# A change to a kernel

A Trainium2 kernel in raw Bass. Each change is traced through the code before it is run; then its result is given, and at the end why.

## The inputs

The reference program's inputs, by name, type and shape:

~~~text
x: float32 [100000, 96]
src: int32 [50000]
dst: int32 [50000]
edge_attr_32: float32 [50000, 32]
edge_attr_96: float32 [50000, 96]
L0_gnn_mW1: float32 [128, 96]
L0_gnn_mb1: float32 [96]
L0_gnn_mW2: float32 [96, 96]
L0_gnn_mb2: float32 [96]
L0_gnn_gW1: float32 [128, 96]
L0_gnn_gb1: float32 [96]
L0_gnn_gW2: float32 [96, 1]
L0_gnn_gb2: float32 [1]
L0_gnn_uW1: float32 [192, 96]
L0_gnn_ub1: float32 [96]
L0_gnn_uW2: float32 [96, 96]
L0_gnn_ub2: float32 [96]
L0_gnn_ln_g: float32 [96]
L0_gnn_ln_b: float32 [96]
L1_gnn_Wm1: float32 [192, 96]
L1_gnn_bm1: float32 [96]
L1_gnn_Wm2: float32 [96, 96]
L1_gnn_bm2: float32 [96]
L1_gnn_Wu1: float32 [192, 96]
L1_gnn_bu1: float32 [96]
L1_gnn_Wu2: float32 [96, 96]
L1_gnn_bu2: float32 [96]
L2_gnn_W: float32 [96, 96]
L2_gnn_b: float32 [96]
L3_gnn_W0: float32 [96, 96]
L3_gnn_b0: float32 [96]
L3_gnn_W1: float32 [96, 96]
L3_gnn_b1: float32 [96]
L3_gnn_W2: float32 [96, 96]
L3_gnn_b2: float32 [96]
~~~

## The kernel

This version passes the check below. Parts that the changes do not touch are left out, as marked.

~~~python
from contextlib import ExitStack
import concourse.bass as bass
from concourse import mybir
F32 = mybir.dt.float32
F16 = mybir.dt.float16
I32 = mybir.dt.int32
ALU = mybir.AluOpType
ACT = mybir.ActivationFunctionType
P = 128
D = 96
DA = 32
N = 100000
E = 50000
G = 4
GE = G * P
EG = 98
ET = EG * G
E_PAD = EG * GE
NG = (N + GE - 1) // GE
# ... lines 20 to 24 left out
EPS = 1e-5
# ... lines 26 to 29 left out
ROOT = 12
# ... lines 31 to 33 left out
    def __init__(self, sem, base=0):
        self.sem, self.base = sem, base
def need(eng, count, value):
    sem, base = (count.sem, count.base) if isinstance(count, Count) else (count, 0)
    if not isinstance(value, int) or value > 0:
        eng.wait_ge(sem, value + base)
class Group:
    def __init__(self, turn, c):
        self.turn, self.c = turn, c
        self.j = c if turn is None else turn * UNROLL + c
    def shift(self, by):
        return Group(self.turn, self.c + by)
    def at(self, slots):
        return self.c % slots
    def use(self, slots):
        return self.c // slots if self.turn is None else self.turn * (UNROLL // slots) + self.c // slots
def landed(g, slots, dmas=1):
    return 16 * dmas * (g.use(slots) + 1)
def freed(g, slots, dmas=1):
    return 16 * dmas * g.use(slots)
def ended(n, slots, s, dmas=1):
    return 16 * dmas * ((n - s + slots - 1) // slots)
def rounds(n, stages):
    return n + max(stage[1] for stage in stages)
def pipelined(eng, n, stages):
    most = max(stage[1] for stage in stages)
    last = max([n + most] + [stage[2] for stage in stages if len(stage) > 2])
    first = (most + 2 * UNROLL - 1) // UNROLL * UNROLL
    turns = (n - 1 - first) // UNROLL
    def step(g):
        for stage, lag, *always in stages:
            if g.turn is not None or (always and g.c < always[0]) or (not always and 0 <= g.c - lag < n):
                stage(g.shift(-lag))
    for i in range(first):
        step(Group(None, i))
    with eng.Fori(0, turns) as turn:
        for c in range(UNROLL):
            step(Group(turn, first + c))
    for i in range(first + turns * UNROLL, last):
        step(Group(None, i))
def build(nc, a, out):
    with ExitStack() as ctx:
        def sb(name, shape, dt=F32):
            return ctx.enter_context(nc.sbuf_tensor(name, shape, dt))
# ... lines 78 to 84 left out
        t1 = dram("t1", (E_PAD + N, D))
        t2 = dram("t2", (E_PAD + N + E_PAD, D))
# ... lines 87 to 89 left out
        before = sb("before", [HI, HI])
# ... lines 91 to 107 left out
        rows = sb("rows", [P, 5, D])
# ... lines 109 to 136 left out
        idx = sb("idx", [P, 6, 2, G], I32)
        idx_out = sb("idx_out", [P, 3, G], I32)
        got = sb("got", [P, 3, 2, GI, 2])
        xs = sb("xs", [P, 6, G, D])
        xd = sb("xd", [P, 6, G, D])
        hs = sb("hs", [P, 3, G, P])
        hd = sb("hd", [P, 6, G, D])
# ... lines 144 to 149 stand in the diff
        res = sb("res", [P, 2, 3 * G])
        root1 = sb("root1", [P, 3 * G])
        rstd = sb("rstd", [P, 3, 3, G])
        nmr = sb("nmr", [P, 3, 3, G])
        scaled = sb("scaled", [P, 3, 2, G])
        neg_half = sb("neg_half", [P, 1])
# ... lines 156 to 163 left out
        msg = sb("msg", [P, 2, G, D + 1])
        same = sb("same", [P, 3, G, P])
# ... lines 166 to 172 left out
        xb = sb("xb", [P, 3, G, D])
        dego = xb[0:HI, :, :, :].rearrange("p s c d -> p (s c d)")[:, 0:LO]
        xn = sb("xn", [P, 6, G, D])
        blk = xn[0:LB, 0:4, :, :].rearrange("p s c d -> p (s c d)").rearrange("p (k b e) -> p k b e", k=3, b=4)
        xo = sb("xo", [P, 3, G, D])
        oo = sb("oo", [P, 3, G, D])
        bank = [ctx.enter_context(nc.psum_tensor(f"bank{i}", [P, 512], F32)) for i in range(8)]
# ... lines 180 to 196 left out
        pool_turn = sem("pool_turn")
# ... lines 198 to 204 left out
        def Phase(tag, n, counts, slots, own=(), after=None):
            made = {}
            for name in counts:
                made[name] = Count(sem(f"{tag}_{name}")) if after is None else \
                    Count(after[name].sem, after[name].base + after["n"] * after["counts"][name])
            for name, (many, dmas) in slots.items():
                made[name] = []
                for s in range(many):
                    if after is None:
                        made[name].append(Count(sem(f"{tag}_{name}{s}")))
                        continue
                    extra = 16 if name == "attr" and s == (EG - 1) % many else 0
                    last = after[name][s]
                    base = last.base + ended(after["n"], many, s, after["slots"][name][1]) + extra
                    made[name].append(Count(last.sem, base))
            for name in own:
                made[name] = Count(sem(f"{tag}_{name}"))
            return dict(made, n=n, counts=counts, slots=slots)
        dn = Phase("dense", NG, dict(norm=1, mom=2, t1=1, r1=1, z1=1, g1=1, u1=1, upd=7, t2=1, r2=1, z2=1, g2=1,
# ... lines 224 to 242 stand in the diff
            return g.turn is None and g.c == n - 1
        def node_view(t, first):
            return t[bass.ds(first, GE), :].rearrange("(p c) d -> p c d", c=G)
# ... lines 246 to 248 left out
        def attr_landed(g):
            both = 16 * (attr_dmas_last - 1) if g.turn is None and g.c == EG - 1 else 0
# ... lines 251 to 253 left out
        def _(sp):
# ... lines 255 to 290 left out
            for c, k in ((c1, 2), (c2, 3)):
                sp.dma_start(c[E_PAD:E_PAD + 1, :], rows[0:1, k, :]).then_inc(rows_ready, 16)
# ... lines 293 to 296 left out
            def dense_load(g):
                need(sp, dn["upd"], 7 * (g.j - 5))
                sp.sem_inc(sp_turn, 1)
                need(sp, dn["xb"], g.j - 5)
                sp.sem_inc(sp_turn, 1)
                sp.dma_start(xd[:, g.at(6), :, :], node_view(a["x"], node_start(g.j))).then_inc(dn["x_in"][g.at(6)].sem, 16)
            def dense_store_x1(g):
# ... lines 304 to 307 left out
                sp.sem_inc(sp_turn, 1)
                sp.dma_start(node_view(t1, node_start(g.j) + E_PAD), xn[:, g.at(6), :, :])\
                    .then_inc(dn["x1_out"][g.at(6)].sem, 16)
            def dense_store_x2(g):
                need(sp, dn["fin"], g.j + 1)
                sp.sem_inc(sp_turn, 1)
                need(sp, dn["oo"], g.j + 1)
                if is_last_group(g, NG):
                    before = g.shift(-1)
                    need(sp, dn["x2_out"][before.at(3)], landed(before, 3))
                    need(sp, dn["o_out"][before.at(3)], landed(before, 3))
                sp.sem_inc(sp_turn, 1)
                sp.dma_start(node_view(t2, node_start(g.j) + E_PAD), xo[:, g.at(3), :, :])\
# ... lines 321 to 327 stand in the diff
                    s = g.at(3)
                    if ph is e0:
                        need(sp, ph["tr"], g.j - 2)
                        sp.sem_inc(sp_turn, 1)
                    else:
                        need(sp, ph["msg"], g.j - 2)
                        sp.sem_inc(sp_turn, 1)
                    need(sp, ph["same"], 2 * (g.j - 2))
                    sp.sem_inc(sp_turn, 1)
                    first = g.j * GE
                    if is_last_group(g, EG):
                        full = (E - first) // P
                        rest = E - first - full * P
                        sp.dma_start(into[:, s, 0:full, :], attr[first:first + full * P, :]
                                     .rearrange("(c p) d -> p c d", p=P)).then_inc(ph["attr"][s].sem, 16)
                        sp.dma_start(into[0:rest, s, full, :], attr[E - rest:E, :]).then_inc(ph["attr"][s].sem, 16)
                    else:
                        sp.dma_start(into[:, s, :, :], edge_view(attr, first)).then_inc(ph["attr"][s].sem, 16)
                    sp.dma_start(dst_row[:, s, :], dstp[bass.ds(first, GE + 1)].partition_broadcast(P))\
                        .then_inc(ph["dst"][s].sem, 16)
                def edge_store(g):
# ... lines 349 to 358 stand in the diff
                    for s in range(3):
                        need(sp, source["x_out"][s], ended(EG, 3, s))
                if k == 0:
                    need(sp, e1["upd"], EG)
                def conv_load(g):
                    need(sp, ph["same"], 2 * (g.j - 2))
                    if k in (0, 3):
                        sp.sem_inc(sp_turn, 1)
                        need(sp, ph["upd"], 2 * (g.j - 5))
                    sp.sem_inc(sp_turn, 1)
                    sp.dma_start(dst_row[:, g.at(3), :], dstp[bass.ds(g.j * GE, GE + 1)].partition_broadcast(P))\
                        .then_inc(ph["dst"][g.at(3)].sem, 16)
                    if k in (0, 3):
                        first = g.j * GE + (E_PAD + N if k == 3 else 0)
                        sp.dma_start(xd[:, g.at(6), :, :], edge_view(t2, first)).then_inc(ph["res"][g.at(6)].sem, 16)
                def conv_store(g):
                    need(sp, ph["upd"], 2 * (g.j + 1))
                    sp.sem_inc(sp_turn, 1)
                    t, first = ((t2, E_PAD + N), (c1, 0), (c2, 0))[k]
# ... lines 378 to 384 stand in the diff
                need(sp, conv[3]["scattered"][s], ended(EG, 3, s, G))
                need(sp, dn["o_out"][s], ended(NG, 3, s))
            sp.wait_ge(rows_ready, 32)
        @block.gpsimd
        def _(pool):
# ... lines 390 to 403 left out
            def root(into, of, done):
# ... lines 405 to 412 left out
            def info_gather(g):
                need(pool, dn["kept"], g.j - 2)
                need(pool, dn["idx"], g.j + 1)
                pool.sem_inc(pool_turn, 1)
# ... lines 417 to 420 left out
            def wide(row):
                return row.unsqueeze(1).broadcast_to([P, G, D])
            def dense_xb(g):
                need(pool, dn["x_in"][g.at(6)], landed(g, 6))
                need(pool, dn["upd"], 7 * (g.j - 2))
                pool.sem_inc(pool_turn, 1)
                nc.gpsimd.tensor_tensor(xb[:, g.at(3), :, :], xd[:, g.at(6), :, :], wide(rows[:, 1, :]), ALU.add)\
                    .then_inc(dn["xb"].sem, 1)
            def dense_oo(g):
                need(pool, dn["fin"], g.j + 1)
                need(pool, dn["o_out"][g.at(3)], freed(g, 3))
                pool.sem_inc(pool_turn, 1)
                nc.gpsimd.tensor_tensor(oo[:, g.at(3), :, :], xo[:, g.at(3), :, :], wide(relu_b2[:]), ALU.add)\
                    .then_inc(dn["oo"].sem, 1)
            pipelined(pool, NG, [(dense_xb, 1), (info_gather, 0), (dense_oo, 6)])
            for ph, t in ((e0, a["x"]), (e1, t1)):
                if ph is e1:
                    for s in range(6):
                        need(pool, dn["x1_out"][s], ended(NG, 6, s))
                    for s in range(3):
# ... lines 441 to 456 stand in the diff
                    if k == 0:
                        need(pool, dn["x2_out"][s], ended(NG, 3, s))
                    need(pool, before_ph["x_out"][s], ended(EG, 3, s))
                    if k == 3:
                        need(pool, dn["o_out"][s], ended(NG, 3, s))
                if k == 0:
                    need(pool, e1["norm"], EG)
# ... lines 464 to 466 left out
                def conv_gather(g):
                    need(pool, ph["h"], g.j - 5)
                    need(pool, ph["idx"], g.j + 1)
                    pool.sem_inc(pool_turn, 1)
                    for c in range(G):
                        gather(xs[:, g.at(6), c, :], t[:, :], idx[:, g.at(6), 0, c:c + 1], ph["xs"][g.at(6)])
                def scatter(g):
                    need(pool, ph["upd"], 2 * (g.j + 1))
                    pool.sem_inc(pool_turn, 1)
                    for c in range(G):
                        nc.gpsimd.indirect_dma_start(
# ... lines 478 to 484 stand in the diff
        @block.scalar
        def _(act):
            act.wait_ge(weights_in, 16 * n_weights[0])
            def normed(into, x, b, q):
                for c in range(G):
                    ins = nc.scalar.activation(into[:, c, :], x[:, c, :], ACT.Relu, bias=nmr[:, b, q, c:c + 1],
                                               scale=rstd[:, b, q, c:c + 1])
                return ins
            def norm1(g):
                need(act, dn["root"], ROOT * (g.j + 1))
                need(act, dn["upd"], 7 * (g.j - 3) + 1)
                normed(hd[:, g.at(3), :, :], xd[:, g.at(6), :, :], g.at(3), 0).then_inc(dn["norm"].sem, 1)
            def norm2(g):
                need(act, dn["root"], ROOT * (g.j + 3 + 1))
                need(act, dn["t2"], g.j - 2)
                normed(hs[:, g.at(3), :, 0:D], xn[:, g.at(6), :, :], g.shift(3).at(3), 2).then_inc(dn["norm2"].sem, 1)
# ... lines 501 to 520 left out
            for ph in (e0, e1):
                first = ph is e0
                def norms(g):
# ... lines 524 to 529 left out
                    normed(hd[:, g.at(6), :, :], xd[:, g.at(6), :, :], b, 1).then_inc(ph["norm"].sem, 1)
                def evac(g):
# ... lines 532 to 536 left out
                def hidden(g):
# ... lines 538 to 546 left out
                def message(g):
                    mg = tok(bank[4], D + 1)
                    need(act, ph["tok"], g.j + 1)
                    nc.scalar.activation(gate[:, g.at(2), 0, :], mg[:, :, D], ACT.Tanh, scale=0.5)\
                        .then_inc(ph["msg"].sem, 1)
                    need(act, ph["msg"], 3 * g.j + 1)
                    nc.scalar.activation(gate[:, g.at(2), 1, :], gate[:, g.at(2), 0, :], ACT.Copy, scale=0.5, bias=0.5)\
                        .then_inc(ph["msg"].sem, 1)
                    need(act, ph["seg"], g.j - 1)
                    need(act, ph["msg"], 3 * g.j + 2)
                    for c in range(G):
                        ins = nc.scalar.activation(msg[:, g.at(2), c, 0:D], mg[:, c, 0:D], ACT.Copy,
                                                   scale=gate[:, g.at(2), 1, c:c + 1])
                    ins.then_inc(ph["msg"].sem, 1)
                def update_act(g):
                    need(act, ph["z"], g.j + 1)
# ... lines 563 to 575 stand in the diff
                        need(act, ph["scaled"], g.j + 1)
                    else:
                        need(act, ph["xs"][g.at(6)], landed(g, 6, G))
                    for c in range(G):
                        if k == 1:
                            ins = nc.scalar.activation(msg[:, g.at(2), c, 0:D], xs[:, g.at(6), c, :], ACT.Relu,
                                                       bias=scaled[:, b, 1, c:c + 1], scale=scaled[:, b, 0, c:c + 1])
                        else:
                            ins = nc.scalar.activation(msg[:, g.at(2), c, 0:D], xs[:, g.at(6), c, :], ACT.Relu,
                                                       scale=now[:, g.at(6), 0, c:c + 1])
# ... lines 586 to 592 stand in the diff
            pe.wait_ge(consts, 7)
            for k in range(3):
                pe.wait_ge(blk_f, k + 1)
                if k >= 1:
# ... lines 597 to 613 left out
            def products(into, w, x, done):
                nc.tensor.matmul(into, w, x, start=True, stop=True).then_inc(done.sem, 1)
            def tr1(g):
# ... lines 617 to 620 left out
                ins.then_inc(dn["t1"].sem, 1)
# ... lines 622 to 632 left out
            def tr2(g):
# ... lines 634 to 637 left out
                ins.then_inc(dn["t2"].sem, 1)
# ... lines 639 to 654 left out
            for ph in (e0, e1):
                first = ph is e0
                def tr(g):
# ... lines 658 to 666 left out
                    ins.then_inc(ph["tr"].sem, 1)
                def hid(g):
# ... lines 669 to 673 left out
                    else:
                        nc.tensor.matmul(bank[2][0:D, :], wm1[:, 0, :], hsT[0:D, g.at(2), :], start=True, stop=False)
                        nc.tensor.matmul(bank[2][0:D, :], wm1[:, 1, :], hdT[:, g.at(3), :], start=False, stop=True)\
                            .then_inc(ph["hid"].sem, 1)
                def tokens(g):
# ... lines 679 to 688 left out
                def seg(g):
# ... lines 690 to 695 left out
                    ins.then_inc(ph["seg"].sem, 1)
                def upd_z(g):
# ... lines 698 to 703 left out
                def upd_u(g):
                    need(pe, ph["g"], g.j + 1)
                    need(pe, ph["upd"], 5 * (g.j - 1) + 1 if first else g.j)
                    for c in range(G):
# ... lines 708 to 714 stand in the diff
                def seg(g):
                    need(pe, ph["h"], g.j + 1)
                    need(pe, ph["same"], 2 * (g.j + 1))
                    need(pe, ph["agg"], G * (g.j - 1))
                    for c in range(G):
                        ins = nc.tensor.matmul(bank[g.at(2)][0:m, c * P:(c + 1) * P], msg[:, g.at(2), c, 0:m],
                                               same[:, g.at(3), c, :], start=True, stop=True)
                    ins.then_inc(ph["seg"].sem, 1)
                def apply_w(g):
                    need(pe, ph["agg"], G * (g.j + 1))
                    need(pe, ph["upd"], 2 * (g.j - 1))
                    for c in range(G):
# ... lines 727 to 733 stand in the diff
            nc.vector.memset(st_s[:], NO_NODE).then_inc(pad_set, 1)
            nc.vector.memset(st_d[:], NO_NODE).then_inc(pad_set, 1)
            nc.vector.memset(edge_pad[:], NO_EDGE).then_inc(pad_set, 1)
            nc.vector.memset(neg_half[:], -0.5)
# ... lines 738 to 768 left out
            nc.vector.tensor_tensor(is_last[:], is_last[:], in_tab[:], ALU.mult).then_inc(col_step, 1)
# ... lines 770 to 773 left out
            nc.vector.tensor_tensor(out_at[:], out_at[:], is_last[:], ALU.mult).then_inc(col_step, 1)
            dve.wait_ge(col_step, 6)
            nc.vector.tensor_scalar(out_at[:], out_at[:], FAR, None, ALU.add).then_inc(col_step, 1)
            dve.wait_ge(col_step, 7)
            def one_hot(g):
                need(dve, counted, g.j - 1)
                dve.sem_inc(dve_turn, 1)
# ... lines 781 to 793 left out
            nc.vector.tensor_tensor_scan(cum[:], has[:], degi[:], 0.0, ALU.mult, ALU.add).then_inc(table_step, 1)
# ... lines 795 to 798 left out
            nc.vector.tensor_scalar(cum[:], cum[:], off[:, 0:1], -1.0, ALU.add, ALU.add).then_inc(table_step, 1)
# ... lines 800 to 802 left out
            nc.vector.tensor_tensor(cum[:], cum[:], has[:], ALU.mult).then_inc(table_step, 1)
            dve.wait_ge(table_step, 6)
            nc.vector.tensor_tensor(info[:, :, 0], cum[:], home[:], ALU.add).then_inc(table_step, 1)
            dve.wait_ge(weights_in, 16 * n_weights[0])
            nc.vector.tensor_scalar(relu_b2[:], rows[:, 4, :], 0.0, None, ALU.max).then_inc(idx_step, 1)
            def moments(x, into, q, step, at):
                for c in range(G):
                    ins = nc.vector.bn_stats(stats[:, q, c, :], x[:, c, :])
                ins.then_inc(step.sem, 1)
                need(dve, step, at + 1)
                dve.sem_inc(dve_turn, 1)
                for c in range(G):
                    ins = nc.vector.bn_aggr(into[:, c, :], stats[:, q, c, :])
                ins.then_inc(step.sem, 1)
                need(dve, step, at + 2)
                dve.sem_inc(dve_turn, 1)
            def roots_of(ph, readers):
                def roots(g):
                    b, at = g.at(3), ROOT * g.j
                    for count, value in readers(g):
                        need(dve, count, value)
                    v = nc.vector
                    v.tensor_scalar(var[:], mv[:, b, :, :, 1].rearrange("p q c -> p (q c)"), EPS, None, ALU.add)\
                        .then_inc(ph["root"].sem, 1)
                    need(dve, ph["root"], at + 1)
                    v.tensor_single_scalar(half[:], var[:].bitcast(I32), 1, ALU.arith_shift_right)\
                        .then_inc(ph["root"].sem, 1)
                    need(dve, ph["root"], at + 2)
                    v.tensor_scalar(guess[:].bitcast(I32), half[:], -1.0, GUESS, ALU.mult, ALU.add)\
                        .then_inc(ph["root"].sem, 1)
                    need(dve, ph["root"], at + 3)
                    v.tensor_tensor(sq[:, 0, :], guess[:], guess[:], ALU.mult).then_inc(ph["root"].sem, 1)
                    need(dve, ph["root"], at + 4)
                    v.tensor_tensor(res[:, 0, :], sq[:, 0, :], var[:], ALU.mult).then_inc(ph["root"].sem, 1)
                    need(dve, ph["root"], at + 5)
                    v.scalar_tensor_tensor(out=root1[:], in0=res[:, 0, :], scalar=-NEWTON, in1=guess[:],
                                           op0=ALU.add, op1=ALU.mult).then_inc(ph["root"].sem, 1)
                    need(dve, ph["root"], at + 6)
                    v.tensor_tensor(sq[:, 1, :], root1[:], root1[:], ALU.mult).then_inc(ph["root"].sem, 1)
                    need(dve, ph["root"], at + 7)
                    v.tensor_tensor(res[:, 1, :], sq[:, 1, :], var[:], ALU.mult).then_inc(ph["root"].sem, 1)
                    need(dve, ph["root"], at + 8)
                    v.tensor_scalar(sq[:, 0, :], res[:, 1, :], CUBE[0], CUBE[1], ALU.mult, ALU.add)\
                        .then_inc(ph["root"].sem, 1)
                    need(dve, ph["root"], at + 9)
                    v.tensor_tensor(sq[:, 1, :], sq[:, 0, :], res[:, 1, :], ALU.mult).then_inc(ph["root"].sem, 1)
                    need(dve, ph["root"], at + 10)
                    r = rstd[:, b, :, :].rearrange("p q c -> p (q c)")
                    v.scalar_tensor_tensor(out=r, in0=sq[:, 1, :], scalar=CUBE[2], in1=root1[:],
                                           op0=ALU.add, op1=ALU.mult).then_inc(ph["root"].sem, 1)
                    need(dve, ph["root"], at + 11)
                    v.scalar_tensor_tensor(out=nmr[:, b, :, :].rearrange("p q c -> p (q c)"),
                                           in0=mv[:, b, :, :, 0].rearrange("p q c -> p (q c)"), scalar=-1.0, in1=r,
                                           op0=ALU.mult, op1=ALU.mult).then_inc(ph["root"].sem, 1)
                return roots
            def wide(row):
                return row.unsqueeze(1).broadcast_to([P, G, D])
            def dense_moments(g):
                need(dve, dn["x_in"][g.at(6)], landed(g, 6))
                dve.sem_inc(dve_turn, 1)
                moments(xd[:, g.at(6), :, :], mv[:, g.at(3), 0, :, :], 0, dn["mom"], 2 * g.j)
            def update_y(ph, g, hd_slot, u_bank, per, b, q):
                nc.vector.tensor_tensor(y[:, g.at(2), :, :], hd[:, hd_slot, :, :], tok(u_bank), ALU.add)\
# ... lines 866 to 872 stand in the diff
                for c in range(G):
                    ins = nc.vector.scalar_tensor_tensor(out=yg[:, g.at(2), c, :], in0=y[:, g.at(2), c, :],
                                                         scalar=mv[:, b, q, c, 0:1], in1=rows[:, 0, :],
                                                         op0=ALU.subtract, op1=ALU.mult)
                ins.then_inc(ph["upd"].sem, 1)
# ... lines 878 to 884 stand in the diff
                need(dve, dn["u1"], g.j + 1)
                dve.sem_inc(dve_turn, 1)
                update_y(dn, g, g.at(3), bank[2 + 4 * g.at(2)], 7, g.shift(2).at(3), 1)
            def dense_x(g):
                need(dve, dn["xb"], g.j + 1)
# ... lines 890 to 896 stand in the diff
                need(dve, dn["u2"], g.j + 1)
                need(dve, dn["x2_out"][g.at(3)], freed(g, 3))
                need(dve, dn["oo"], g.j - 2)
                dve.sem_inc(dve_turn, 1)
                nc.vector.tensor_tensor(xo[:, g.at(3), :, :], xn[:, g.at(6), :, :], tok(bank[5 + 2 * g.at(2)]), ALU.add)\
                    .then_inc(dn["fin"].sem, 1)
            def info_idx(g):
                need(dve, dn["got"][g.at(3)], freed(g, 3, 2 * GI))
                dve.sem_inc(dve_turn, 1)
                nc.vector.tensor_copy(idx[:, g.at(6), 0, 0:GI], src_at[:, bass.ds(g.j * GI, GI)])
                nc.vector.tensor_copy(idx[:, g.at(6), 1, 0:GI], dst_at[:, bass.ds(g.j * GI, GI)])\
                    .then_inc(dn["idx"].sem, 1)
            def info_keep(g):
                need(dve, dn["got"][g.at(3)], landed(g, 3, 2 * GI))
                dve.sem_inc(dve_turn, 1)
# ... lines 912 to 930 left out
            nc.vector.tensor_tensor(row_src3[:], row_src[:], in_tab[:], ALU.add).then_inc(idx_step, 1)
            dve.wait_ge(idx_step, 3)
            def match_of(ph):
                def match(g):
                    s = g.at(3)
                    need(dve, ph["dst"][s], landed(g, 3))
                    need(dve, ph["seg"], g.j - 2)
                    need(dve, ph["agg"], G * (g.j - 2))
                    dve.sem_inc(dve_turn, 1)
                    here = dst_row[:, s, 1:1 + GE].rearrange("p (c e) -> p c e", e=P)
                    nc.vector.tensor_tensor(
                        same[:, s, :, :], here,
                        cols[:, 1, bass.ds(g.j * G, G)].unsqueeze(2).broadcast_to([P, G, P]),
                        ALU.is_equal).then_inc(ph["same"].sem, 1)
                    nc.vector.tensor_tensor(
                        goes_on[:, s, :, :], here,
                        dst_row[:, s, 0:GE].rearrange("p (c e) -> p c e", e=P)[:, :, 0:1].broadcast_to([P, G, P]),
                        ALU.is_equal).then_inc(ph["same"].sem, 1)
                return match
            def sums_of(ph, b, m, done):
                def sums(g):
# ... lines 952 to 956 left out
                    dve.sem_inc(dve_turn, 1)
                    for c in range(G):
# ... lines 959 to 961 left out
                        nc.vector.scalar_tensor_tensor(
                            out=aggT[0:m, s, c * P:(c + 1) * P], in0=goes_on[0:m, s, c, :], scalar=carried,
                            in1=b(g)[0:m, c * P:(c + 1) * P], op0=ALU.mult, op1=ALU.add).then_inc(ph["agg"].sem, 1)
                return sums
            for ph in (e0, e1):
                first = ph is e0
                def take_idx(g):
# ... lines 969 to 971 left out
                    dve.sem_inc(dve_turn, 1)
                    nc.vector.tensor_copy(idx[:, s, 0, :], (src_at if first else row_src)[:, bass.ds(g.j * G, G)])
                    nc.vector.tensor_copy(idx[:, s, 1, :], (dst_at if first else row_dst)[:, bass.ds(g.j * G, G)])\
                        .then_inc(ph["idx"].sem, 1)
                def edge_moments(g):
# ... lines 977 to 979 left out
                    dve.sem_inc(dve_turn, 1)
# ... lines 981 to 983 left out
                    ins.then_inc(ph["mom"].sem, 1)
                    need(dve, ph["mom"], 2 * g.j + 1)
                    dve.sem_inc(dve_turn, 1)
# ... lines 987 to 989 left out
                    ins.then_inc(ph["mom"].sem, 1)
                    need(dve, ph["mom"], 2 * g.j + 2)
                def times_drop(g):
                    need(dve, ph["tok"], g.j + 1)
                    need(dve, ph["attr"][g.at(3)], attr_landed(g))
                    need(dve, ph["seg"], g.j - 1)
                    nc.vector.tensor_tensor(msg[:, g.at(2), :, 0:D], tok(bank[4], D + 1)[:, :, 0:D],
                                            drop[:, g.at(3), :, :], ALU.mult).then_inc(ph["msg"].sem, 1)
# ... lines 998 to 1027 stand in the diff
            for k, ph in enumerate(conv):
                m = D + 1 if k == 0 else D
                where = (row_src, row_src3, row_srcc, row_srcc)[k]
                before_ph = e1 if k == 0 else conv[k - 1]
                for s in range(3):
                    need(dve, before_ph["x_out"][s], ended(EG, 3, s))
                nc.vector.memset(aggT[:, 2, GE - 1:GE], 0.0).then_inc(idx_step, 1)
                dve.wait_ge(idx_step, 5 + k)
                def take_idx(g):
# ... lines 1037 to 1039 left out
                    need(dve, ph["upd"], 2 * (g.j - 5))
                    dve.sem_inc(dve_turn, 1)
                    if k:
                        nc.vector.tensor_copy(now[:, s, 0, :], ns[:, bass.ds(g.j * G, G)])
                        nc.vector.tensor_copy(now[:, s, 1, :], nd[:, bass.ds(g.j * G, G)])
                    nc.vector.tensor_copy(idx[:, s, 0, :], where[:, bass.ds(g.j * G, G)]).then_inc(ph["idx"].sem, 1)
# ... lines 1046 to 1058 stand in the diff
                def finish(g):
                    u = tok(bank[2 + g.at(2)], m)
                    s, o = g.at(6), g.at(3)
                    need(dve, ph["u"], g.j + 1)
                    if k in (0, 3):
                        need(dve, ph["res"][s], landed(g, 6))
# ... lines 1065 to 1068 left out
                    dve.sem_inc(dve_turn, 1)
                    if k == 0:
                        nc.vector.reciprocal(gate[:, g.at(2), 0, :], u[:, :, D])
                        nc.vector.tensor_copy(deg[:, bass.ds(g.j * G, G)], u[:, :, D]).then_inc(ph["upd"].sem, 1)
# ... lines 1073 to 1077 left out
                        ins.then_inc(ph["upd"].sem, 1)
# ... lines 1079 to 1084 left out
                    if k < 3:
                        ins.then_inc(ph["upd"].sem, 2)
                        return
                    ins.then_inc(ph["upd"].sem, 1)
                    nc.vector.tensor_copy(idx_out[:, o, :], out_at[:, bass.ds(g.j * G, G)])
                    need(dve, ph["upd"], 2 * g.j + 1)
                    nc.vector.scalar_tensor_tensor(out=xo[:, o, :, :], in0=y[:, g.at(2), :, :], scalar=0.0,
# ... lines 1092 to 1103 stand in the diff
_INS = ['x', 'src', 'dst', 'edge_attr_32', 'edge_attr_96',
        'L0_gnn_mW1', 'L0_gnn_mb1', 'L0_gnn_mW2', 'L0_gnn_mb2', 'L0_gnn_gW1', 'L0_gnn_gb1', 'L0_gnn_gW2',
        'L0_gnn_gb2', 'L0_gnn_uW1', 'L0_gnn_ub1', 'L0_gnn_uW2', 'L0_gnn_ub2', 'L0_gnn_ln_g', 'L0_gnn_ln_b',
        'L1_gnn_Wm1', 'L1_gnn_bm1', 'L1_gnn_Wm2', 'L1_gnn_bm2', 'L1_gnn_Wu1', 'L1_gnn_bu1', 'L1_gnn_Wu2',
# ... lines 1108 to 1125 left out
~~~

## The check

Each version is built for the chip and then run in the instruction-level simulator with its race detector on. The run must end, and the outputs must be finite and agree with the reference within bounds. A version can fail by a data race, a semaphore race, a deadlock, NaN or inf, wrong values, a read of memory that it has not written, or a refusal by the build. The simulator fills memory that was never written with NaN and refuses most reads of bytes that still belong to an earlier tile.

## Change 1, to the kernel above

~~~diff
--- before.py
+++ after.py
@@ -144,6 +144,7 @@
         stats = sb("stats", [P, 3, G, 6])
         mv = sb("mv", [P, 3, 3, G, 2])
         var = sb("var", [P, 3 * G])
+        mve = sb("mve", [P, 3, G])
         half = sb("half", [P, 3 * G], I32)
         guess = sb("guess", [P, 3 * G])
         sq = sb("sq", [P, 2, 3 * G])
@@ -224,19 +225,18 @@
                                      u2=1, fin=1, norm2=1, xb=1, oo=1, idx=1, kept=1),
                    dict(x_in=(6, 1), x1_out=(6, 1), x2_out=(3, 1), o_out=(3, 1), got=(3, 2 * GI)), ["root"])
         e0 = Phase("edge", EG, dict(idx=1, mom=2, norm=1, same=2, tr=1, trr=1, hid=1, act=1, tok=1, msg=3, seg=1,
-                                    agg=G, z=1, g=1, u=1, upd=5),
+                                    agg=G, z=1, g=1, u=1, upd=5, xb=1),
                    dict(xs=(6, G), xd=(6, G), attr=(3, 1), dst=(3, 1), x_out=(3, 1)), ["root0"])
-        e1 = Phase("edge", EG, dict(e0["counts"], msg=1, upd=1), e0["slots"], ["root1"], after=e0)
+        e1 = Phase("edge", EG, dict(e0["counts"], msg=1, upd=1, xb=0), e0["slots"], ["root1"], after=e0)
         e0["root"], e1["root"] = e0["root0"], e1["root1"]
         conv = []
         for k in range(4):
             conv.append(Phase(
-                "conv", EG, dict(idx=1, mom=2 if k < 2 else 0, scaled=1 if k == 1 else 0, same=2, h=1, seg=1,
+                "conv", EG, dict(idx=1, mom=2 if k < 2 else 0, var=k < 2, std=k < 2, nmr=k < 2, scaled=1 if k == 1 else 0, same=2, h=1, seg=1,
                                  agg=G, u=1, upd=2),
                 dict(xs=(6, G), dst=(3, 1), res=(6, 1 if k in (0, 3) else 0), x_out=(3, 1 if k < 3 else 0),
                      scattered=(3, G if k == 3 else 0)),
-                [f"root{k}"], after=conv[k - 1] if k else None))
-            conv[k]["root"] = conv[k][f"root{k}"]
+                after=conv[k - 1] if k else None))
         def node_start(j):
             return min(j * GE, N - GE) if isinstance(j, int) else j * GE
         def is_last_group(g, n):
@@ -321,7 +321,7 @@
                     .then_inc(dn["x2_out"][g.at(3)].sem, 16)
                 sp.dma_start(node_view(out, node_start(g.j)), oo[:, g.at(3), :, :]).then_inc(dn["o_out"][g.at(3)].sem, 16)
             pipelined(sp, NG, [(dense_load, 0), (dense_store_x1, 5), (dense_store_x2, 8)])
-            def edge_phase(ph, t, last):
+            def edge_phase(ph, t, last, behind):
                 attr = a["edge_attr_32"] if ph is e0 else a["edge_attr_96"]
                 into = hs[:, :, :, D:D + DA] if ph is e0 else drop[:, :, :, :]
                 def edge_load(g):
@@ -349,10 +349,10 @@
                     need(sp, ph["upd"], last * (g.j + 1))
                     sp.sem_inc(sp_turn, 1)
                     sp.dma_start(edge_view(t, g.j * GE), xo[:, g.at(3), :, :]).then_inc(ph["x_out"][g.at(3)].sem, 16)
-                pipelined(sp, EG, [(edge_load, 1), (edge_store, 7)])
+                pipelined(sp, EG, [(edge_load, 1), (edge_store, behind)])
             need(sp, dn["t2"], NG)
-            edge_phase(e0, t1, 5)
-            edge_phase(e1, t2, 1)
+            edge_phase(e0, t1, 5, 8)
+            edge_phase(e1, t2, 1, 7)
             for k, ph in enumerate(conv):
                 if k in (0, 3):
                     source = e1 if k == 0 else conv[0]
@@ -378,7 +378,7 @@
                     sp.dma_start(edge_view(t, g.j * GE + first), xo[:, g.at(3), :, :])\
                         .then_inc(ph["x_out"][g.at(3)].sem, 16)
                 need(sp, e1["same"] if k == 0 else conv[k - 1]["same"], 2 * EG)
-                pipelined(sp, EG, [(conv_load, 1)] + ([(conv_store, 6)] if k < 3 else []))
+                pipelined(sp, EG, [(conv_load, 1)] + ([(conv_store, 7 if k < 2 else 6)] if k < 3 else []))
             for s in range(3):
                 need(sp, conv[1]["x_out"][s], ended(EG, 3, s))
                 need(sp, conv[2]["x_out"][s], ended(EG, 3, s))
@@ -441,16 +441,28 @@
                         need(pool, e0["x_out"][s], ended(EG, 3, s))
                 else:
                     need(pool, dn["upd"], 7 * NG)
+                    need(pool, dn["fin"], NG)
+                    for s in range(6):
+                        need(pool, dn["x1_out"][s], ended(NG, 6, s))
                 def edge_gather(g):
                     need(pool, ph["norm"], g.j - 5)
-                    need(pool, ph["upd"], (5 if ph is e0 else 1) * (g.j - 5))
+                    if ph is e0:
+                        need(pool, ph["xb"], g.j - 5)
+                    else:
+                        need(pool, ph["upd"], g.j - 5)
                     need(pool, ph["idx"], g.j + 1)
                     pool.sem_inc(pool_turn, 1)
                     for c in range(G):
                         gather(xs[:, g.at(6), c, :], t[:, :], idx[:, g.at(6), 0, c:c + 1], ph["xs"][g.at(6)])
                     for c in range(G):
                         gather(xd[:, g.at(6), c, :], t[:, :], idx[:, g.at(6), 1, c:c + 1], ph["xd"][g.at(6)])
-                pipelined(pool, EG, [(edge_gather, 0)])
+                def edge_xb(g):
+                    need(pool, ph["xd"][g.at(6)], landed(g, 6, G))
+                    need(pool, ph["upd"], 5 * (g.j - 5))
+                    pool.sem_inc(pool_turn, 1)
+                    nc.gpsimd.tensor_tensor(xn[:, g.at(6), :, :], xd[:, g.at(6), :, :], wide(rows[:, 1, :]), ALU.add)\
+                        .then_inc(ph["xb"].sem, 1)
+                pipelined(pool, EG, [(edge_gather, 0)] + ([(edge_xb, 2)] if ph is e0 else []))
             for k, ph in enumerate(conv):
                 before_ph = e1 if k == 0 else conv[k - 1]
                 for s in range(3):
@@ -478,7 +490,17 @@
                             out=out[:, :], out_offset=bass.IndirectOffsetOnAxis(ap=idx_out[:, g.at(3), c:c + 1], axis=0),
                             in_=xo[:, g.at(3), c, :], in_offset=None, bounds_check=N - 1, oob_is_err=False)\
                             .then_inc(ph["scattered"][g.at(3)].sem, 16)
-                pipelined(pool, EG, [(conv_gather, 0)] + ([(scatter, 5)] if k == 3 else []))
+                def conv_root(g):
+                    need(pool, ph["var"], g.j + 1)
+                    need(pool, ph["h"], g.j - 2)
+                    if k == 1:
+                        need(pool, ph["scaled"], g.j - 2)
+                    need(pool, ph["nmr"], g.j - 2)
+                    pool.sem_inc(pool_turn, 1)
+                    nc.gpsimd.tensor_tensor(rstd[:, g.at(3), 0, :], mve[:, g.at(3), :],
+                                            neg_half[:, 0:1].broadcast_to([P, G]), ALU.pow).then_inc(ph["std"].sem, 1)
+                pipelined(pool, EG, [(conv_gather, 0)] + ([(conv_root, 2)] if k < 2 else []) +
+                          ([(scatter, 5)] if k == 3 else []))
                 if k == 0:
                     need(pool, ph["upd"], 2 * EG)
                     root(nd[:], deg[:], nd_made)
@@ -563,13 +585,13 @@
                     need(act, ph["u"], g.j - 1)
                     nc.scalar.activation(u1[0:D, g.at(2), :], bank[6][0:D, :], ACT.Gelu if first else ACT.Relu,
                                          bias=bias[:, 2:3] if first else bias[:, 4:5]).then_inc(ph["g"].sem, 1)
-                pipelined(act, EG, ([(message, 3)] if first else []) + [(update_act, 4), (norms, 2), (evac, 2), (hidden, 2)])
+                pipelined(act, EG, [(norms, 2)] + ([(message, 3)] if first else []) + [(evac, 2), (update_act, 5), (hidden, 2)])
             for k, ph in enumerate(conv):
                 def rows_in(g):
-                    b = g.shift(2).at(3)
+                    b = g.at(3)
                     need(act, ph["seg"], g.j - 1)
                     if k == 0:
-                        need(act, ph["root"], ROOT * (g.j + 2 + 1))
+                        need(act, ph["nmr"], g.j + 1)
                         normed(msg[:, g.at(2), :, 0:D], xs[:, g.at(6), :, :], b, 0).then_inc(ph["h"].sem, 1)
                         return
                     if k == 1:
@@ -586,7 +608,7 @@
                     ins.then_inc(ph["h"].sem, 1)
                 if k >= 2:
                     need(act, ph["idx"], 1)
-                pipelined(act, EG, [(rows_in, 2)])
+                pipelined(act, EG, [(rows_in, 3 if k < 2 else 2)])
         @block.tensor
         def _(pe):
             pe.wait_ge(weights_in, 16 * n_weights[0])
@@ -708,7 +730,10 @@
                         ins = nc.tensor.matmul(tok(bank[7])[:, c, :], u1[:, g.at(2), c * P:(c + 1) * P],
                                                (uw2 if first else wu2)[:], start=True, stop=True)
                     ins.then_inc(ph["u"].sem, 1)
-                pipelined(pe, EG, [(seg, 4), (tokens, 3), (upd_z, 4), (tr, 2), (upd_u, 4), (hid, 2)])
+                if first:
+                    pipelined(pe, EG, [(seg, 4), (tokens, 3), (tr, 2), (upd_u, 6), (upd_z, 5), (hid, 2)])
+                else:
+                    pipelined(pe, EG, [(seg, 4), (tokens, 3), (tr, 2), (upd_z, 5), (hid, 2), (upd_u, 5)])
                 need(pe, ph["upd"], (5 if first else 1) * EG)
             for k, ph in enumerate(conv):
                 m = D + 1 if k == 0 else D
@@ -727,7 +752,7 @@
                         ins = nc.tensor.matmul(tok(bank[2 + g.at(2)], m)[:, c, :], aggT[0:m, g.at(3), c * P:(c + 1) * P],
                                                w2[:] if k == 0 else w3[:, k - 1, :], start=True, stop=True)
                     ins.then_inc(ph["u"].sem, 1)
-                pipelined(pe, EG, [(apply_w, 4), (seg, 3)])
+                pipelined(pe, EG, [(apply_w, 5), (seg, 4)] if k < 2 else [(apply_w, 4), (seg, 3)])
                 need(pe, ph["upd"], 2 * EG)
         @block.vector
         def _(dve):
@@ -866,7 +891,7 @@
                     .then_inc(ph["upd"].sem, 1)
                 need(dve, ph["upd"], per * g.j + 1)
                 moments(y[:, g.at(2), :, :], mv[:, b, q, :, :], q, ph["upd"], per * g.j + 1)
-            def update_x(ph, g, lag, per, q, into):
+            def update_x(ph, g, lag, per, q, into, shifted):
                 b = g.shift(lag).at(3)
                 need(dve, ph["root"], ROOT * (g.j + lag + 1))
                 dve.sem_inc(dve_turn, 1)
@@ -878,7 +903,7 @@
                 need(dve, ph["upd"], per * g.j + 4)
                 for c in range(G):
                     ins = nc.vector.scalar_tensor_tensor(out=into[:, c, :], in0=yg[:, g.at(2), c, :],
-                                                         scalar=rstd[:, b, q, c:c + 1], in1=xb[:, g.at(3), c, :],
+                                                         scalar=rstd[:, b, q, c:c + 1], in1=shifted[:, c, :],
                                                          op0=ALU.mult, op1=ALU.add)
                 ins.then_inc(ph["upd"].sem, 1)
             def dense_y(g):
@@ -890,7 +915,7 @@
                 need(dve, dn["x1_out"][g.at(6)], freed(g, 6))
                 need(dve, dn["fin"], g.j - 5)
                 dve.sem_inc(dve_turn, 1)
-                update_x(dn, g, 2, 7, 1, xn[:, g.at(6), :, :])
+                update_x(dn, g, 2, 7, 1, xn[:, g.at(6), :, :], xb[:, g.at(3), :, :])
                 need(dve, dn["upd"], 7 * g.j + 5)
                 moments(xn[:, g.at(6), :, :], mv[:, g.shift(3).at(3), 2, :, :], 2, dn["upd"], 7 * g.j + 5)
             def dense_finish(g):
@@ -998,30 +1023,30 @@
                 def new_y(g):
                     need(dve, ph["u"], g.j + 1)
                     dve.sem_inc(dve_turn, 1)
-                    nc.vector.tensor_tensor(xb[:, g.at(3), :, :], xd[:, g.at(6), :, :], wide(rows[:, 1, :]), ALU.add)
-                    update_y(ph, g, g.at(6), bank[7], 5, g.shift(5).at(3), 2)
+                    update_y(ph, g, g.at(6), bank[7], 5, g.shift(7).at(3), 2)
                 def new_x(g):
                     need(dve, ph["x_out"][g.at(3)], freed(g, 3))
                     if first:
-                        update_x(ph, g, 5, 5, 2, xo[:, g.at(3), :, :])
+                        need(dve, ph["xb"], g.j + 1)
+                        update_x(ph, g, 7, 5, 2, xo[:, g.at(3), :, :], xn[:, g.at(6), :, :])
                         return
                     need(dve, ph["u"], g.j + 1)
                     nc.vector.tensor_tensor(xo[:, g.at(3), :, :], xd[:, g.at(6), :, :], tok(bank[7]), ALU.add)\
                         .then_inc(ph["upd"].sem, 1)
                 def read_rows(g):
-                    return ((ph["norm"], g.j - 4),)
+                    return ((ph["norm"], g.j - 4 if g.turn is not None else min(g.j - 4, EG)),)
                 if not first:
                     for s in range(3):
                         need(dve, e0["x_out"][s], ended(EG, 3, s))
                     nc.vector.memset(aggT[:, 2, GE - 1:GE], 0.0).then_inc(idx_step, 1)
                     dve.wait_ge(idx_step, 4)
                 sums = sums_of(ph, lambda g: bank[5], D, ph["z"])
-                roots = (roots_of(ph, read_rows), 0, EG + 5)
+                roots = (roots_of(ph, read_rows), 0, EG + (7 if first else 2))
                 if first:
-                    stages = [(take_idx, 0), (edge_moments, 2), (match_of(ph), 2), (new_y, 5), roots, (sums, 4), (new_x, 5)]
+                    stages = [(take_idx, 0), (edge_moments, 2), (match_of(ph), 2), (new_y, 7), roots, (sums, 4), (new_x, 7)]
                 else:
-                    stages = [(take_idx, 0), (edge_moments, 2), roots, (match_of(ph), 2), (times_drop, 3),
-                              (sums, 4), (new_x, 5)]
+                    stages = [(take_idx, 0), (edge_moments, 2), roots, (match_of(ph), 2), (new_x, 6),
+                              (times_drop, 3), (sums, 4)]
                 pipelined(dve, EG, stages)
                 need(dve, ph["z"], EG)
                 need(dve, ph["norm"], EG)
@@ -1046,13 +1071,22 @@
                 def row_moments(g):
                     need(dve, ph["xs"][g.at(6)], landed(g, 6, G))
                     dve.sem_inc(dve_turn, 1)
-                    moments(xs[:, g.at(6), :, :], mv[:, g.shift(2).at(3), 0, :, :], 0, ph["mom"], 2 * g.j)
-                def read_rows(g):
-                    return ((ph["h"], g.j - 4),)
+                    moments(xs[:, g.at(6), :, :], mv[:, g.at(3), 0, :, :], 0, ph["mom"], 2 * g.j)
+                    need(dve, ph["mom"], 2 * g.j + 2)
+                    need(dve, ph["std"], g.j - 2)
+                    nc.vector.tensor_scalar(mve[:, g.at(3), :], mv[:, g.at(3), 0, :, 1], EPS, None, ALU.add)\
+                        .then_inc(ph["var"].sem, 1)
+                def minus_mean(g):
+                    need(dve, ph["std"], g.j + 1)
+                    need(dve, ph["h"], g.j - 2)
+                    if k == 1:
+                        need(dve, ph["scaled"], g.j - 2)
+                    nc.vector.scalar_tensor_tensor(out=nmr[:, g.at(3), 0, :], in0=mv[:, g.at(3), 0, :, 0], scalar=-1.0,
+                                                   in1=rstd[:, g.at(3), 0, :], op0=ALU.mult, op1=ALU.mult)\
+                        .then_inc(ph["nmr"].sem, 1)
                 def times_ns(g):
-                    b = g.shift(2).at(3)
-                    need(dve, ph["root"], ROOT * (g.j + 2 + 1))
-                    need(dve, ph["h"], g.j - 2)
+                    b = g.at(3)
+                    need(dve, ph["nmr"], g.j + 1)
                     nc.vector.tensor_tensor(scaled[:, b, 0, :], rstd[:, b, 0, :], now[:, g.at(6), 0, :], ALU.mult)
                     nc.vector.tensor_tensor(scaled[:, b, 1, :], nmr[:, b, 0, :], now[:, g.at(6), 0, :], ALU.mult)\
                         .then_inc(ph["scaled"].sem, 1)
@@ -1092,12 +1126,12 @@
                                                    in1=xd[:, s, :, :], op0=ALU.max, op1=ALU.add)\
                         .then_inc(ph["upd"].sem, 1)
                 sums = sums_of(ph, lambda g: bank[g.at(2)], m, ph["u"])
-                stages = [(take_idx, 0)]
-                if k < 2:
-                    stages += [(row_moments, 2), (roots_of(ph, read_rows), 0, EG + 2)]
-                if k == 1:
-                    stages += [(times_ns, 2)]
-                pipelined(dve, EG, stages + [(match_of(ph), 2), (sums, 3), (finish, 4)])
+                if k >= 2:
+                    stages = [(match_of(ph), 2), (sums, 3), (finish, 4)]
+                else:
+                    stages = [(minus_mean, 3)] + ([(times_ns, 3)] if k == 1 else []) + \
+                        [(row_moments, 2), (match_of(ph), 2), (sums, 4), (finish, 5)]
+                pipelined(dve, EG, [(take_idx, 0)] + stages)
                 if k == 0:
                     need(dve, ph["upd"], 2 * EG)
                     dve.wait_ge(nd_made, 1)
~~~

### Trace

1. Hunks in order, no judgement.
 - SBUF: adds `mve` [P,3,G].
 - Phases: adds semaphore `edge_xb`; adds conv counts `var`, `std`, `nmr` for k<2; drops conv `root0..root3`.
 - SP: `edge_store` lag is 8 (e0) or 7 (e1); `conv_store` lag is 7 for k<2.
 - Pool: extra waits on `fin` and `x1_out` before e0. `edge_xb` writes `xn`, reading `xd` and `rows`. `conv_root` writes `rstd` from `mve` by `ALU.pow`.
 - ACT: new stage orders and lags; `rows_in` waits `nmr`, slot `g.at(3)`.
 - PE: new orders for the edge phases; conv lags 5 and 4 for k<2.
 - DVE: `update_x` takes `shifted`; new_y/new_x lag 7 (e0); new_x lag 6 (e1); `roots` ends at EG+7 or EG+2; conv gets `minus_mean` in place of `roots_of`.

2. Names, space, semaphores. `mve` is 3*4*4 = 48 bytes per partition, small. Semaphores: +1 (`xb`), +3 (`var`, `std`, `nmr`), -4 (conv roots), net 0. `var=k < 2` is a bool; `base + n*True` is base+98, and `False` gives 0. For k=1 the bases are 98 for `var`, `std` and `nmr`. `e1` has `xb=0` and never uses it. Each new semaphore is incremented only by compute instructions of one engine, so no wait can be met by a different mix of increments.

3. Legality of the Pool instructions. `edge_xb` adds SBUF fp32 to `wide(rows[:,1,:])`, the form `dense_xb` has. `conv_root` reads `mve`, `neg_half[:,0:1].broadcast_to([P, G])`, and writes `rstd`; all are SBUF, so the Trainium skill's ban on GpSimd touching PSUM is not met. `neg_half` is set at the start of DVE, long before any `var` increment on that engine, and Pool waits `var` at g+1. The body of `root` is left out.

4. `xn` in e0. Could Pool overwrite `xn` while dense work still reads it? Readers are `x1_out` DMAs (all six slots waited), the `moments` in `dense_x` (`need(pool, dn["upd"], 7 * NG)`), `dense_finish` (`need(pool, dn["fin"], NG)`), and `norm2`, whose result feeds the second dense block ending in `fin`. Slot reuse: `edge_xb(g)` waits `upd` 5*(g-5), which is new_x(g-6) complete. new_x(g) waits `xb` g+1. The gather into `xd` slot g%6 waits `xb` g-5, so xb(g-6) has read, and `norm` g-5 covers moments and norms. new_y no longer reads `xd`. Closed.

5. e0 mv and root slots. At iteration i, new_y(i-7) writes `mv` slot i%3, q=2, then `roots(i)`, then new_x(i-7) waits ROOT*(i-7+7+1)=ROOT*(i+1). Last: group 97 at i=104 needs ROOT*105, and `EG + 7` gives i up to 104. The `norm` wait at i=104 would be 100, above the 98 increments of e0; `min(g.j - 4, EG)` makes it 98. Inside Fori, i runs 18..95, so values stay at or below 91. e1: norms need the root two iterations on, i.e. 99, and EG+2 supplies 99; its `norm` wait is at most 95.

6. Deadlock in e0, middle trip i=50.
 - DVE: take_idx(50), moments(48), match(48), new_y(43), roots(50), sums(46), new_x(43).
 - ACT: norms(48), message(47), evac(48), update_act(45), hidden(48).
 - PE: seg(46), tokens(47), tr(48), upd_u(44), upd_z(45), hid(48).
 new_y(43) needs u(43) from PE trip 49, behind tr(47), which needs norms(47) and so roots(49): an earlier DVE trip. u(43) needs g(43) of ACT trip 48, which needs z(43) of PE trip 48. upd_u(44) waits `upd` 5*43+1, i.e. y(43), which needs nothing from PE trip 50. sums(46) needs seg(46), first in PE trip 50; its message(46) is ACT trip 49. match(48) needs seg(45), PE trip 49. No cycle.

7. `evac` and `hdT`. `hdT` has three slots in the printed `hid`; if upd_z reads it too, evac(48) reuses the slot of 45, and upd_z(45) moved to the same trip. Does evac(48) then stall for ever? The waits in `evac` are left out. A wait on z(45) would close: upd_z(45) needs agg(45) (DVE trip 49) and follows upd_u(44), which needs g(44) from ACT trip 49 and y(43). None needs evac(48). A wait on g(45) would not close, since update_act(45) follows evac(48), but no printed line shows one.

8. e0 stores and norms. `edge_store(42)` at SP trip 50 needs x(42), DVE trip 49. new_x(43) needs store(40), SP trip 48, behind edge_load(47), which waits same of 44 and tr of 44: both earlier. `hd` slot for norms(48) was used by y(42), DVE trip 49; the exact wait is left out, but either y or x of 42 precedes roots(50).

9. e1, trip 50. DVE: roots(50), match(48), new_x(44), times_drop(47), sums(46). PE: seg(46), tokens(47), tr(48), upd_z(45), hid(48), upd_u(45). u(44) is PE trip 49 and needs g(44) in ACT trip 49, which precedes hidden(47) there; PE issues hid(47) before upd_u(44), so neither waits on the other. tokens(47) needs hidden(47), ACT trip 49. upd_u(44) waits new_x(43), DVE trip 49. Gather(50) waits new_x(44), in DVE trip 50 after take_idx(50), and its data is needed by DVE only at trip 52. Closed.

10. Conv rings, k=0 and 1. row_moments(g) writes `mve` after `std` g-2 (Pool has read g-3), and reads `mv` after `mom` 2g+2. `conv_root(g)` waits `var` g+1, `h` g-2, `nmr` g-2, and for k=1 `scaled` g-2: every reader of `rstd` slot g%3 is covered. `minus_mean(g)` waits `std` g+1, `h` g-2 and `scaled` g-2 before overwriting `nmr`. times_ns dropped its `h` g-2, but minus_mean(g), ahead of it on DVE, already waited it. `scaled` is then read by rows_in after its own count.

11. Phase edges. `need` skips values of 0 or less, so groups 0..2 have no `h` wait. Conv0: Pool waits `e1["norm"]` EG, and DVE waits `z` and `norm` EG before `var`. Conv1: Pool waits `upd` 2*EG before `root(nd...)`, and DVE waits the same. ACT writing `msg` slot 0 in conv0 waits `nmr` 1, which DVE issues only after `z` EG, hence after all e1 segs.

12. Conv deadlock, trip 50. minus_mean(47) needs std(47), Pool trip 49: gather(49) needs h(43), conv_root(47) needs var(47) of DVE trip 49, and h(44). rows_in(44) needs nmr(44), DVE trip 47. sums(46) needs seg(46), which follows apply_w(45) using agg(45) of DVE trip 49; h(46) needs nmr(46), trip 49, and `scaled` likewise. finish(45) needs u(45), PE trip 50. take_idx(50) needs finish(44), trip 49. conv_store(43) needs finish(43), trip 48. Acyclic. k>=2 keeps its old lags.

13. Values. `rstd` becomes (var+EPS)^-0.5 and `nmr` is -mean*rstd, the same quantities `normed` consumes as scale and bias; e0 adds the same row to the same `xd`.

14. Weighing: no printed line yields a fault. The riskiest new access is Pool's write of `rstd`, closed by `need(pool, ph["h"], g.j - 2)` with the `var`, `scaled` and `nmr` waits. The main residue is the unseen wait in `evac`. The forecast is a pass.

Verdict before the run: it passes the check (chance of passing: 83 in 100).

### Result

The version passed the check.

## Why change 1 passed

A near version deadlocked:

~~~text
DeadlockException: Deadlock detected!
simulate(): machine quiescent with 29 timeline(s) still parked — deadlock:
  core 0 I-10246: parked on SemWait { wait: SyncWait { sync_type: semaphore, id: 178, ant_name: Some("edge_upd"), wait_mode: sem_ge_imm, wait_value: Some(490), wait_reg: None }, receive_overhead_ns: 12 }
  core 0 I-1035: parked on SemWait { wait: SyncWait { sync_type: semaphore, id: 178, ant_name: Some("edge_upd"), wait_mode: sem_ge_imm, wait_value: Some(485), wait_reg: None }, receive_overhead_ns: 0 }
[cut]
~~~

From that version to this one:

~~~diff
--- before.py
+++ after.py
@@ -1035,5 +1035,5 @@
                         .then_inc(ph["upd"].sem, 1)
                 def read_rows(g):
-                    return ((ph["norm"], g.j - 4),)
+                    return ((ph["norm"], g.j - 4 if g.turn is not None else min(g.j - 4, EG)),)
                 if not first:
                     for s in range(3):
~~~

The easiest place to break was the drain of `e0`. `new_y` and `new_x` move to lag 7, so `roots` must run to `EG + (7 if first else 2)`, that is i = 0 to 104. `read_rows` asks for `norm` at i - 4, which reaches 99 at i = 103 and 100 at i = 104. `norms` increments `norm` only 98 times in `e0`. The old end, `EG + 5`, stopped at i = 102 and asked for exactly 98.

The line that keeps it right is `min(g.j - 4, EG)`: 98 already means every group's norms have read their rows.

The near version had plain `g.j - 4`. At i = 103 the order is `new_y` of group 96, then `roots`, then `new_x` of group 96. If `roots` waits for a 99th increment that only `e1` could give, `upd` stays at 480 + 3 = 483. The parked waits fit: 485 = 5*97 is the store of group 96, and 490 = 5*98 is `need(pe, ph["upd"], (5 if first else 1) * EG)`. These are followers; the `norm` wait itself is likely among the cut lines.

The rule, from the code: a wait must not ask for more increments than can be issued while it is still parked.

The trace in hindsight. The forecast was right. Step 5 decided it: the wait "would be 100, above the 98 increments of e0", and the cap makes it 98. Recounted, the first excess comes one trip earlier, 99 at i = 103; the step's own number for i = 104 holds. Step 14 ranked Pool's write of `rstd` as riskiest, though the near run broke at the place step 5 closed. Step 5's Fori range of 18 to 95 rests on `UNROLL`, which is left out. Steps 7 and 8 rest on left-out waits in `evac` and `norms`; the pass settles, for the simulator, that `evac` does not stall for ever. Nothing was run on a chip.

To carry over. When a pipeline stage's lag grows and another stage is run past the last group to feed it, recount that stage's other waits on the extra trips against the total increments their phase issues.
